# Reordered SP-queue schedule of loads and stores for the software-pipelined expert slot loop

A Trainium2 kernel in raw Bass, reviewed for correctness before it was run.

## The reference

~~~python
import numpy as np
import jax
import jax.numpy as jnp
def _softmax(x, axis=-1):
    return jax.nn.softmax(x, axis=axis)
def _gelu(x):
    return jax.nn.gelu(x, approximate=True)
def _silu(x):
    return jax.nn.silu(x)
def _sigmoid(x):
    return jax.nn.sigmoid(x)
def _layernorm(x, axis=-1, eps=1e-05):
    m = jnp.mean(x, axis=axis, keepdims=True)
    v = jnp.var(x, axis=axis, keepdims=True)
    return (x - m) / jnp.sqrt(v + eps)
def _scatter_add(tgt, idx, src, axis=0):
    return tgt.at[idx].add(src)
def _segment_sum(src, seg, n):
    return jax.ops.segment_sum(src, seg, n)
kernel_name = 'mk_xattn_ffn_d1_seqx_r4_502e00'
def setup_inputs(seed: int=0):
    np.random.seed(seed)
    _w = jnp.asarray
    def _rec_inputs():
        import jax
        import jax.numpy as jnp
        _rk = jax.random.key(seed)
        x = 7.22e-05 + 1 * jax.random.normal(jax.random.fold_in(_rk, 1), (2, 1024, 256), jnp.float32)
        _lenS = 1024 - jax.random.randint(jax.random.fold_in(_rk, 7), (2,), 0, max(1, 1024 // 4) + 1, jnp.int32)
        _lenS2 = 154 - jax.random.randint(jax.random.fold_in(_rk, 8), (2,), 0, max(1, 154 // 4) + 1, jnp.int32)
        _ctx_1024P = jax.random.normal(jax.random.fold_in(_rk, 11), (2, 16, 256), jnp.float32)
        _ctx_1024c = jax.random.dirichlet(jax.random.fold_in(_rk, 511), 0.3 * jnp.ones((16,), jnp.float32), (2, 154))
        _ctx_1024t = jnp.einsum('bsk,bkd->bsd', _ctx_1024c, _ctx_1024P)
        _ctx_1024t = _ctx_1024t * jax.lax.rsqrt(jnp.mean(jnp.square(_ctx_1024t)) + 1e-12) * 0.953939
        ctx_1024 = -1.52775e-05 + 0.999936 * (_ctx_1024t + 0.3 * jax.random.normal(jax.random.fold_in(_rk, 611), (2, 154, 256), jnp.float32))
        _validS = jnp.arange(1024)[None, :] < _lenS[:, None]
        _validS2 = jnp.arange(154)[None, :] < _lenS2[:, None]
        _causal = jnp.tril(jnp.ones((1024, 1024), dtype=bool))
        mask_BxSxS2_bk0 = jnp.logical_not(jnp.broadcast_to(_validS2[:, None, :], (2, 1024, 154)))
        return (x, ctx_1024, mask_BxSxS2_bk0)
    x, ctx_1024, mask_BxSxS2_bk0 = _rec_inputs()
    def _L0_xattn_setup():
        import jax, jax.numpy as jnp
        import numpy as np
        B, TQ, TK, D, ATTN = (16, 128, 512, 256, 256)
        key = jax.random.key(seed)
        k1, k2, k3, k4 = jax.random.split(key, 4)
        dec_out = jax.random.normal(k1, (B, TQ, D), dtype=jnp.float32)
        enc_out = jax.random.normal(k2, (B, TK, D), dtype=jnp.float32)
        enc_mask = jax.random.randint(k3, (B, TQ, TK), 0, 2) == 1
        W_attn = jax.random.normal(k4, (ATTN, 2 * D), dtype=jnp.float32) * (np.sqrt(6.0) * np.sqrt(6.0 / (2 * D + ATTN)))
        return {'dec_out': dec_out, 'enc_out': enc_out, 'enc_mask': enc_mask, 'W_attn': W_attn}
    _L0_xattn_all = _L0_xattn_setup()
    _L0_xattn_in = {k: v for k, v in _L0_xattn_all.items() if k in ('W_attn',)}
    del _L0_xattn_all
    def _L0_ffn_setup():
        import jax, jax.numpy as jnp
        import numpy as np
        D = 256
        H = 256
        E = 8
        K = 2
        I = 2 * 256
        ROUTE_SCALE = 1.0
        key = jax.random.key(seed)
        ks = jax.random.split(key, 12)
        s = lambda *sh: 1.0 / np.sqrt(sh[-1])
        return {'x': jax.random.normal(ks[0], (1, 512, D), jnp.float32), 'gate_w': jax.random.normal(ks[1], (E, D), jnp.float32) * s(E, D), 'w1': jax.random.normal(ks[2], (E, H, D), jnp.float32) * s(H, D), 'b1': jax.random.normal(ks[3], (E, H), jnp.float32) * 0.01, 'w2': jax.random.normal(ks[4], (E, D, H), jnp.float32) * s(D, H), 'b2': jax.random.normal(ks[5], (E, D), jnp.float32) * 0.01, 'w3': jax.random.normal(ks[6], (E, H, D), jnp.float32) * s(H, D), 'b3': jax.random.normal(ks[7], (E, H), jnp.float32) * 0.01, 'sw1': jax.random.normal(ks[8], (I, D), jnp.float32) * s(I, D), 'sw2': jax.random.normal(ks[9], (I, D), jnp.float32) * s(I, D), 'sw3': jax.random.normal(ks[10], (D, I), jnp.float32) * s(D, I)}
    _L0_ffn_all = _L0_ffn_setup()
    _L0_ffn_in = {k: v for k, v in _L0_ffn_all.items() if k in ('gate_w', 'w1', 'b1', 'w2', 'b2', 'w3', 'b3', 'sw1', 'sw2', 'sw3')}
    del _L0_ffn_all
    return {'x': x, 'ctx_1024': ctx_1024, 'mask_BxSxS2_bk0': mask_BxSxS2_bk0, 'L0_xattn_W_attn': _L0_xattn_in['W_attn'], 'L0_ffn_gate_w': _L0_ffn_in['gate_w'], 'L0_ffn_w1': _L0_ffn_in['w1'], 'L0_ffn_b1': _L0_ffn_in['b1'], 'L0_ffn_w2': _L0_ffn_in['w2'], 'L0_ffn_b2': _L0_ffn_in['b2'], 'L0_ffn_w3': _L0_ffn_in['w3'], 'L0_ffn_b3': _L0_ffn_in['b3'], 'L0_ffn_sw1': _L0_ffn_in['sw1'], 'L0_ffn_sw2': _L0_ffn_in['sw2'], 'L0_ffn_sw3': _L0_ffn_in['sw3']}
def reference(x, ctx_1024, mask_BxSxS2_bk0, L0_xattn_W_attn, L0_ffn_gate_w, L0_ffn_w1, L0_ffn_b1, L0_ffn_w2, L0_ffn_b2, L0_ffn_w3, L0_ffn_b3, L0_ffn_sw1, L0_ffn_sw2, L0_ffn_sw3):
    import jax
    import jax.numpy as jnp
    def _L0_xattn_ref(dec_out, enc_out, enc_mask, W_attn):
        import jax, jax.numpy as jnp
        import numpy as np
        B, TQ, TK, D, ATTN = (16, 128, 512, 256, 256)
        attn = jnp.einsum('bqd,bkd->bqk', dec_out, enc_out)
        attn = jnp.where(enc_mask, -jnp.inf, attn)
        attn = jax.nn.softmax(attn, axis=2)
        context = jnp.einsum('bqk,bkd->bqd', attn, enc_out)
        cat = jnp.concatenate([context, dec_out], axis=2)
        output = jnp.einsum('bqf,af->bqa', cat, W_attn)
        return output
    def _L0_ffn_ref(x, gate_w, w1, b1, w2, b2, w3, b3, sw1, sw2, sw3):
        import jax, jax.numpy as jnp
        import numpy as np
        D = 256
        H = 256
        E = 8
        K = 2
        I = 2 * 256
        ROUTE_SCALE = 1.0
        B, S, _ = x.shape
        xt = x.reshape(-1, D)
        logits = xt @ gate_w.T
        scores = jax.nn.softmax(logits.astype(jnp.float32), axis=-1)
        top_vals, idx = jax.lax.top_k(scores, K)
        weights = jnp.take_along_axis(scores, idx, axis=1).astype(x.dtype) * ROUTE_SCALE
        xs = xt[:, None, :] * weights[:, :, None]
        y = jnp.zeros_like(xt)
        for e in range(E):
            mask = (idx == e).astype(x.dtype)
            h = jax.nn.silu(jnp.einsum('tkd,hd->tkh', xs, w1[e]) + b1[e])
            x2 = jnp.einsum('tkh,dh->tkd', h, w2[e]) + b2[e]
            x3 = jnp.einsum('tkd,hd->tkh', xs, w3[e]) + b3[e]
            y = y + jnp.sum(x2 * x3 * mask[:, :, None], axis=1)
        z = jax.nn.silu(xt @ sw1.T) * (xt @ sw2.T) @ sw3.T
        return (y + z).reshape(B, S, D)
    x = x + _L0_xattn_ref(_layernorm(x, axis=-1), ctx_1024, mask_BxSxS2_bk0, L0_xattn_W_attn)
    x = x + _L0_ffn_ref(_layernorm(x, axis=-1), L0_ffn_gate_w, L0_ffn_w1, L0_ffn_b1, L0_ffn_w2, L0_ffn_b2, L0_ffn_w3, L0_ffn_b3, L0_ffn_sw1, L0_ffn_sw2, L0_ffn_sw3)
    return x
_drawn_inputs = setup_inputs
def setup_inputs(seed=0):
    import zlib
    import numpy as np
    out = dict(_drawn_inputs(seed))
    spreads = {}
    factors = {'L0_ffn_gate_w': 2.896, 'L0_ffn_b1': 64.0, 'L0_ffn_b2': 37.698, 'L0_ffn_b3': 64.0}
    for name, (base, spread) in spreads.items():
        noise = np.random.default_rng([zlib.crc32(name.encode()), seed]).standard_normal(out[name].shape)
        drawn = base * np.exp(spread * noise) if base else spread * noise
        out[name] = jnp.asarray(drawn.astype(out[name].dtype))
    for name, factor in factors.items():
        out[name] = (out[name] * factor).astype(out[name].dtype)
    return out
~~~

## The kernel before

This version deadlocked:

~~~text
DeadlockException: Deadlock detected!
simulate(): machine quiescent with 7 timeline(s) still parked — deadlock:
  core 0 I-1156: parked on SemWait { wait: SyncWait { sync_type: semaphore, id: 161, ant_name: Some("s_xin1"), wait_mode: sem_ge_imm, wait_value: Some(32), wait_reg: None }, receive_overhead_ns: 12 }
  core 0 I-2452: parked on SemWait { wait: SyncWait { sync_type: semaphore, id: 172, ant_name: Some("s_y"), wait_mode: sem_ge_reg, wait_value: None, wait_reg: Some("SP_tmp_94") }, receive_overhead_ns: 0 }
  core 0 I-2526: parked on SemWait { wait: SyncWait { sync_type: semaphore, id: 170, ant_name: Some("s_p2"), wait_mode: sem_ge_imm, wait_value: Some(1), wait_reg: None }, receive_overhead_ns: 11 }
  core 0 I-346: parked on SemWait { wait: SyncWait { sync_type: semaphore, id: 173, ant_name: Some("s_yout0"), wait_mode: sem_ge_imm, wait_value: Some(208), wait_reg: None }, receive_overhead_ns: 8 }
  core 0 I-593: parked on SemWait { wait: SyncWait { sync_type: semaphore, id: 163, ant_name: Some("s_xinP"), wait_mode: sem_ge_reg, wait_value: None, wait_reg: Some("Activation_tmp_590") }, receive_overhead_ns: 8 }
  core 0 I-595: parked on DeviceAcquire { device: Engine { engine: Activation, component: WAIT_STAGE }, role: OTHER, parts: DeviceParts { mask: 65535, mode: 0 } }
  core 0 I-596: parked on DeviceAcquire { device: Engine { engine: Activation, component: WAIT_STAGE }, role: OTHER, parts: DeviceParts { mask: 65535, mode: 0 } }
[cut]
~~~

~~~python
import numpy as np
import concourse.bass as bass
from concourse import mybir
from contextlib import ExitStack
F32 = mybir.dt.float32
BF16 = mybir.dt.bfloat16
I32 = mybir.dt.int32
U8 = mybir.dt.uint8
U32 = mybir.dt.uint32
ALU = mybir.AluOpType
ACT = mybir.ActivationFunctionType
AX = mybir.AxisListType
B, S, KEYS, D = 2, 1024, 154, 256
H, E, TOP, I = 256, 8, 2, 512
P = 128
KD = D // P
TILES = B * S // P
G = 4
GROUPS = TILES // G
GT = G * P
IC = I // P
SLOTS = TOP * TILES + E - 1
U = 3
assert SLOTS % U == 0
XR = 8
GR = 4
EPS = 1e-5
FAR = -1e30
ORDER = [("qk", 0), ("pt", 0), ("pv", 0), ("ht", 0)]
ORDER += [("qk", 1), ("s", 0, 0), ("pt", 1), ("s", 0, 1), ("pv", 1), ("s", 0, 2), ("ht", 1)]
ORDER += [("qk", 2), ("s", 0, 3), ("pt", 2), ("zo", 0), ("pv", 2), ("s", 1, 0), ("ht", 2)]
ORDER += [("qk", 3), ("s", 1, 1), ("pt", 3), ("s", 1, 2), ("pv", 3), ("s", 1, 3), ("ht", 3)]
ORDER += [("choose",), ("zo", 1), ("place",)]
ORDER += [("xs", 0), ("s", 2, 0), ("xs", 1), ("s", 2, 1), ("xs", 2), ("s", 2, 2), ("xs", 3), ("s", 2, 3)]
ORDER += [("xs", 4), ("zo", 2), ("xs", 5), ("xs", 6), ("xs", 7)]
ORDER += [("s", 3, 0), ("s", 3, 1), ("s", 3, 2), ("s", 3, 3), ("zo", 3)]
def build(nc, x_in, xt_in, ctx_in, mask_in, wa_in, wb_in, gate_in, w13_in, b13_in, w2_in, b2_in,
          sw1_in, sw2_in, sw3_in, out, xs_dram, ys_dram):
    stack = ExitStack()
    with stack:
        def sb(name, shape, dt=F32):
            return stack.enter_context(nc.sbuf_tensor(name, shape, dt))
        def ps(name, shape, dt=F32):
            return stack.enter_context(nc.psum_tensor(name, shape, dt))
        def sem(name):
            return stack.enter_context(nc.semaphore(name))
        ident = sb("ident", [P, P])
        before = sb("before", [P, P], BF16)
        ones = sb("ones", [P, P], BF16)
        expert8 = sb("expert8", [P, E])
        slot_no = sb("slot_no", [1, SLOTS])
        half = sb("half", [P, G])
        zeros = sb("zeros", [P, D])
        w13 = sb("w13", [P, E, KD, 2 * H])
        w2 = sb("w2", [P, E, KD, D])
        sw1 = sb("sw1", [P, KD, I])
        sw2 = sb("sw2", [P, KD, I])
        sw3 = sb("sw3", [P, IC, D])
        b13 = sb("b13", [P, E, 2 * H])
        b2 = sb("b2", [P, E, D])
        gate = sb("gate", [P, KD, E])
        waT = sb("waT", [P, KD, D])
        wb = sb("wb", [P, KD, D])
        wbT = sb("wbT", [P, KD, D])
        def views(name, sizes, arena=None):
            n = sum(int(np.prod(shape)) for shape in sizes.values())
            arena = arena if arena is not None else sb(name, [P, n])
            found, at = {}, 0
            for key, shape in sizes.items():
                size = int(np.prod(shape))
                ap = arena[:, at:at + size]
                if len(shape) > 1:
                    names = "abcd"[:len(shape)]
                    ap = ap.rearrange(f"p ({' '.join(names)}) -> p {' '.join(names)}", **dict(zip(names, shape)))
                found[key] = ap
                at += size
            return arena, found
        arena, early = views("arena", {
            "ctx": (B, 2, D), "ctxc": (B, 2, D), "ctxT": (B, KD, 2 * P), "ctxcT": (B, KD, 2 * P), "ew": (B, 2, D),
            "xT": (KD, 2, GT), "masked": (G, KEYS), "expd": (G, KEYS), "prob": (G, 2 * P), "probT": (2, GT)})
        _, late = views("arena", {
            "xs": (XR, D), "xin": (U, D), "xinT": (U, KD, P), "u13": (U, 2 * H), "h1": (U, H), "h1T": (U, KD, P),
            "x2": (D,), "y": (U, D), "yg": (GR, TOP, D)}, arena)
        ctx, ctxc, ctxT, ctxcT, ew = (early[k] for k in ("ctx", "ctxc", "ctxT", "ctxcT", "ew"))
        xT, masked, expd, prob, probT = (early[k] for k in ("xT", "masked", "expd", "prob", "probT"))
        xs, xin, xinT, u13, h1, h1T, x2, y, yg = late.values()
        x = sb("x", [P, TILES, D])
        mask = sb("mask", [P, TILES, KEYS], U8)
        h = sb("h", [P, TILES, D])
        hT = sb("hT", [P, GROUPS, KD, GT])
        bstat = sb("bstat", [P, 6])
        wstat = sb("wstat", [P, 6, 6])
        wmean = sb("wmean", [P, 6, 2])
        stat = sb("stat", [P, G, 6])
        mean = sb("mean", [P, 2, G, 2])
        vare = sb("vare", [P, 2, G])
        rstd = sb("rstd", [P, 2, G])
        top = sb("top", [P, G])
        nbias = sb("nbias", [P, G])
        total = sb("total", [P, G])
        scaled = sb("scaled", [P, G])
        rinv = sb("rinv", [P, G])
        gated = sb("gated", [P, 2, GT])
        hz = sb("hz", [P, IC, GT])
        logit = sb("logit", [P, TILES, E])
        best = sb("best", [P, TOP, TILES])
        equal = sb("equal", [P, TILES, E])
        number = sb("number", [P, TILES])
        chosen = sb("chosen", [P, TOP, TILES, E])
        rest = sb("rest", [P, TILES, E])
        expl = sb("expl", [P, TILES, E])
        part = sb("part", [P, TILES, E])
        weight = sb("weight", [P, TOP, TILES])
        lsum = sb("lsum", [P, TILES])
        either = sb("either", [P, TILES + 1, E], BF16)
        count = sb("count", [P, E], I32)
        ntile = sb("ntile", [P, E], I32)
        cum = sb("cum", [P, 4, E // 2 + E])
        base = sb("base", [P, E])
        spot = sb("spot", [P, TILES, E])
        place = sb("place", [P, TOP, TILES])
        place_i = sb("place_i", [P, TOP, TILES], U32)
        ended = sb("ended", [1, SLOTS, E])
        owner_f = sb("owner_f", [1, SLOTS])
        owner = sb("owner", [1, SLOTS], I32)
        pA = ps("pA", [P, G, D])
        pT = ps("pT", [P, 2, 512])
        pZ = ps("pZ", [P, 2, 512])
        pO = ps("pO", [P, G, D])
        pU = [pA[:, 0:2, :].rearrange("p a b -> p (a b)"), pA[:, 2:4, :].rearrange("p a b -> p (a b)"), pT[:, 0, :]]
        pXT = pT[:, 1, 0:KD * P]
        pHT = pZ[:, 0, 0:KD * P]
        p2 = [pZ[:, 1, 0:D], pO[:, 0, :], pO[:, 2, :]]
        s_const = sem("s_const")
        s_sel = sem("s_sel")
        s_x = [sem(f"s_xload{g}") for g in range(GROUPS)]
        s_xT = [sem(f"s_xT{g}") for g in range(2)]
        s_ctx = sem("s_ctx")
        s_ctx0 = sem("s_ctx0")
        s_wa = sem("s_wa")
        s_mask = sem("s_mask")
        s_gate = sem("s_gate")
        s_sw = sem("s_sw")
        s_we = sem("s_we")
        s_fill = sem("s_fill")
        s_center = sem("s_center")
        s_prepT = sem("s_prepT")
        s_prepE = sem("s_prepE")
        s_ewT = sem("s_ewT")
        s_ew = sem("s_ew")
        s_var = sem("s_var")
        s_eps = sem("s_eps")
        s_rstd = sem("s_rstd")
        s_qk = sem("s_qk")
        s_masked = sem("s_masked")
        s_nbias = sem("s_nbias")
        s_exp = sem("s_exp")
        s_prob = sem("s_prob")
        s_pt = sem("s_pt")
        s_ptA = sem("s_ptA")
        s_ptD = sem("s_ptD")
        s_pv = sem("s_pv")
        s_x1 = sem("s_x1")
        s_h = sem("s_h")
        s_ht = sem("s_ht")
        s_hTa = sem("s_hTa")
        s_hTd = sem("s_hTd")
        s_lg = sem("s_lg")
        s_logit = sem("s_logit")
        s_z1 = sem("s_z1")
        s_z2 = sem("s_z2")
        s_gated = sem("s_gated")
        s_hz = sem("s_hz")
        s_zo = sem("s_zo")
        s_zadd = sem("s_zadd")
        s_lmax = sem("s_lmax")
        s_expl = sem("s_expl")
        s_either = sem("s_either")
        s_rank = sem("s_rank")
        s_owner = sem("s_owner")
        s_xs = sem("s_xs")
        s_scat = [sem(f"s_scat{i}") for i in range(XR)]
        s_xin = [sem(f"s_xin{i}") for i in range(U)]
        s_xinP = sem("s_xinP")
        s_xinT = sem("s_xinT")
        s_u = sem("s_u")
        s_u13 = sem("s_u13")
        s_h1 = sem("s_h1")
        s_h1P = sem("s_h1P")
        s_h1T = sem("s_h1T")
        s_p2 = sem("s_p2")
        s_x2 = sem("s_x2")
        s_y = sem("s_y")
        s_yout = [sem(f"s_yout{i}") for i in range(U)]
        s_yg = [sem(f"s_yg{i}") for i in range(GR)]
        s_sum = sem("s_sum")
        s_out = sem("s_out")
        s_dve = sem("s_dve")
        xT_v = xt_in.rearrange("(k p) n -> p k n", p=P)
        x_v = x_in.rearrange("(t p) d -> p t d", p=P)
        xs_v = xs_dram.rearrange("(j p) d -> j p d", p=P)
        ys_v = ys_dram.rearrange("(j p) d -> j p d", p=P)
        out_v = out.rearrange("(t p) d -> t p d", p=P)
        block = stack.enter_context(nc.Block())
        @block.sync
        def _(sp):
            def load_group(g):
                if g >= 2:
                    sp.wait_ge(s_pv, g - 1)
                sp.dma_start(xT[:, :, g % 2, :], xT_v[:, :, g * GT:(g + 1) * GT]).then_inc(s_xT[g % 2], 16)
                sp.dma_start(x[:, g * G:(g + 1) * G, :], x_v[:, g * G:(g + 1) * G, :]).then_inc(s_x[g], 16)
            sp.wait_ge(s_ctx0, 1)
            sp.dma_start(ctx[:, :, 0, :], ctx_in[:, 0:P, :].rearrange("b p d -> p b d")).then_inc(s_ctx, 16)
            sp.dma_start(ctx[0:KEYS - P, :, 1, :], ctx_in[:, P:KEYS, :].rearrange("b p d -> p b d")).then_inc(s_ctx, 16)
            load_group(0)
            sp.dma_start(mask[:], mask_in).then_inc(s_mask, 16)
            sp.dma_start(gate[:], gate_in).then_inc(s_gate, 16)
            load_group(1)
            sp.dma_start(sw1[:], sw1_in).then_inc(s_sw, 16)
            sp.dma_start(sw2[:], sw2_in).then_inc(s_sw, 16)
            sp.dma_start(sw3[:], sw3_in).then_inc(s_sw, 16)
            load_group(2)
            load_group(3)
            sp.wait_ge(s_const, 1)
            sp.dma_start(xs_dram.rearrange("(j p) d -> p j d", p=P),
                         zeros[:].rearrange("p (o d) -> p o d", o=1).to_broadcast([P, SLOTS, D])).then_inc(s_fill, 16)
            sp.dma_start(w13[:], w13_in).then_inc(s_we, 16)
            sp.dma_start(w2[:], w2_in).then_inc(s_we, 16)
            sp.dma_start(b13[:], b13_in.to_broadcast([P, E, 2 * H])).then_inc(s_we, 16)
            sp.dma_start(b2[:], b2_in.to_broadcast([P, E, D])).then_inc(s_we, 16)
            for i in range(XR):
                sp.wait_ge(s_scat[i], 16 * (TOP * TILES // XR))
            def load(j, s):
                sp.dma_start(xin[:, s, :], xs_v[j]).then_inc(s_xin[s], 16)
            def store(j, s):
                sp.wait_ge(s_y, j + 1)
                sp.dma_start(ys_v[j], y[:, s, :]).then_inc(s_yout[s], 16)
            for j in range(U):
                load(j, j)
            def tile(j, s, more):
                if more:
                    sp.wait_ge(s_xinP, j + 1)
                    load(j + U, s)
                store(j, s)
            with sp.Fori(0, SLOTS // U - 1) as n:
                for s in range(U):
                    tile(n * U + s, s, True)
            for s in range(U):
                tile(SLOTS - U + s, s, False)
            for t in range(TILES):
                sp.wait_ge(s_sum, t + 1)
                sp.dma_start(out_v[t], x[:, t, :]).then_inc(s_out, 16)
            sp.wait_ge(s_out, 16 * TILES)
        @block.gpsimd
        def _(pool):
            nc.gpsimd.memset(ctx[:], 0.0).then_inc(s_ctx0, 1)
            nc.gpsimd.memset(ident[:], 0.0).then_inc(s_sel, 1)
            nc.gpsimd.memset(ones[:], 1.0).then_inc(s_sel, 1)
            nc.gpsimd.memset(half[:], -0.5).then_inc(s_sel, 1)
            nc.gpsimd.memset(prob[:], 0.0).then_inc(s_sel, 1)
            nc.gpsimd.memset(either[:], 0.0).then_inc(s_sel, 1)
            nc.gpsimd.memset(cum[:], 0.0).then_inc(s_sel, 1)
            nc.gpsimd.iota(expert8[:], pattern=[[1, E]], base=-E, channel_multiplier=0,
                           allow_small_or_imprecise_dtypes=True).then_inc(s_sel, 1)
            nc.gpsimd.iota(slot_no[:], pattern=[[1, SLOTS]], base=0, channel_multiplier=0,
                           allow_small_or_imprecise_dtypes=True).then_inc(s_sel, 1)
            pool.wait_ge(s_sel, 8)
            nc.gpsimd.affine_select(out=ident[:], in_=ident[:], compare_op=ALU.not_equal, fill=1.0, base=0,
                                    pattern=[[-1, P]], channel_multiplier=1).then_inc(s_sel, 1)
            nc.gpsimd.affine_select(out=before[:], in_=ones[:], compare_op=ALU.is_gt, fill=0.0, base=0,
                                    pattern=[[1, P]], channel_multiplier=-1).then_inc(s_sel, 1)
            nc.gpsimd.memset(zeros[:], 0.0).then_inc(s_const, 1)
            for stage in ORDER:
                if stage[0] in ("qk", "pv"):
                    n = 2 * stage[1] + (stage[0] == "pv")
                    if n == 0:
                        pool.wait_ge(s_sel, 10)
                    pool.wait_ge(s_var, n + 1)
                    nc.gpsimd.tensor_tensor(rstd[:, n % 2, :], vare[:, n % 2, :], half[:], ALU.pow).then_inc(s_rstd, 1)
            pool.wait_ge(s_fill, 16)
            for n in range(TOP * TILES):
                t, k = n // TOP, n % TOP
                pool.wait_ge(s_xs, n + 1)
                nc.gpsimd.indirect_dma_start(
                    out=xs_dram, out_offset=bass.IndirectOffsetOnAxis(ap=place_i[:, k, t:t + 1], axis=0),
                    in_=xs[:, n % XR, :], in_offset=None).then_inc(s_scat[n % XR], 16)
            for s in range(U):
                pool.wait_ge(s_yout[s], 16 * (SLOTS // U))
            for t in range(TILES):
                if t >= GR:
                    pool.wait_ge(s_sum, t - GR + 1)
                for k in range(TOP):
                    nc.gpsimd.indirect_dma_start(
                        out=yg[:, t % GR, k, :], out_offset=None, in_=ys_dram,
                        in_offset=bass.IndirectOffsetOnAxis(ap=place_i[:, k, t:t + 1], axis=0)
                    ).then_inc(s_yg[t % GR], 16)
        @block.scalar
        def _(act):
            act.dma_start(waT[:], wa_in).then_inc(s_wa, 16)
            act.dma_start(wb[:], wb_in).then_inc(s_wa, 16)
            for n, (dst, bank) in enumerate([(ctxT[:, 0], 0), (ctxT[:, 1], 1), (ctxcT[:, 0], 0), (ctxcT[:, 1], 1), (wbT[:], 0)]):
                act.wait_ge(s_prepT, n + 1)
                nc.scalar.activation(dst.rearrange("p k n -> p (k n)"), pT[:, bank, :], ACT.Copy).then_inc(s_prepE, 1)
            for b in range(B):
                act.wait_ge(s_ewT, b + 1)
                nc.scalar.activation(ew[:, b].rearrange("p k n -> p (k n)"), pZ[:, b, :], ACT.Copy).then_inc(s_ew, 1)
            n_s = 0
            for stage in ORDER:
                name, g = stage[0], stage[1] if len(stage) > 1 else None
                if name == "qk":
                    act.wait_ge(s_nbias, g + 1)
                    if g:
                        act.wait_ge(s_prob, g)
                    for i in range(G):
                        nc.scalar.activation(expd[:, i, :], masked[:, i, :], ACT.Exp, bias=nbias[:, i:i + 1],
                                             scale=rstd[:, 0, i:i + 1], accum_out=total[:, i:i + 1]).then_inc(s_exp, 1)
                if name == "pt":
                    act.wait_ge(s_pt, g + 1)
                    if g:
                        act.wait_ge(s_pv, g)
                    nc.scalar.activation(probT[:, 0, :], pT[:, 0, :], ACT.Copy).then_inc(s_ptA, 1)
                if name == "ht":
                    act.wait_ge(s_ht, g + 1)
                    nc.scalar.activation(hT[:, g, 0, :], pT[:, 0, :], ACT.Copy).then_inc(s_hTa, 1)
                if name == "s":
                    act.wait_ge(s_z1, n_s + 1)
                    if n_s >= 2:
                        act.wait_ge(s_hz, n_s - 1)
                    nc.scalar.activation(gated[:, n_s % 2, :], pZ[:, 0, :], ACT.Silu).then_inc(s_gated, 1)
                    n_s += 1
                if name == "choose":
                    act.wait_ge(s_lmax, 1)
                    nc.scalar.activation(expl[:], part[:], ACT.Exp).then_inc(s_expl, 1)
            def xin_copy(j, s):
                act.wait_ge(s_xinP, j + 1)
                nc.scalar.activation(xinT[:, s].rearrange("p k n -> p (k n)"), pXT, ACT.Copy).then_inc(s_xinT, 1)
            xin_copy(0, 0)
            xin_copy(1, 1)
            def tile(j, s, more):
                if more:
                    xin_copy(j + 2, (s + 2) % U)
                act.wait_ge(s_u13, j + 1)
                nc.scalar.activation(h1[:, s, :], u13[:, s, 0:H], ACT.Silu).then_inc(s_h1, 1)
            with act.Fori(0, SLOTS // U - 1) as n:
                for s in range(U):
                    tile(n * U + s, s, True)
            for s in range(U):
                tile(SLOTS - U + s, s, s < U - 2)
        @block.tensor
        def _(pe):
            pe.wait_ge(s_sel, 10)
            pe.wait_ge(s_ctx, 32)
            def turn(dst, src):
                return nc.tensor.transpose(dst, src, ident[:])
            for n, (src, bank) in enumerate([(ctx[:, 0], 0), (ctx[:, 1], 1), (ctxc[:, 0], 0), (ctxc[:, 1], 1), (wb, 0)]):
                if n >= 2:
                    pe.wait_ge(s_prepE, n - 1)
                    pe.wait_ge(s_center, min(n - 1, 3))
                for k in range(KD):
                    for c in range(2):
                        last = turn(pT[:, bank, (2 * k + c) * P:(2 * k + c + 1) * P], src[:, c, k * P:(k + 1) * P])
                last.then_inc(s_prepT, 1)
            pe.wait_ge(s_wa, 32)
            for b in range(B):
                for c in range(2):
                    for k in range(KD):
                        last = nc.tensor.matmul(pZ[:, b, c * D:(c + 1) * D], ctxT[:, b, k, c * P:(c + 1) * P], waT[:, k, :],
                                                start=(k == 0), stop=(k == KD - 1))
                last.then_inc(s_ewT, 1)
            pe.wait_ge(s_prepE, 5)
            pe.wait_ge(s_ew, 2)
            n_s = n_z = 0
            for stage in ORDER:
                name, g = stage[0], stage[1] if len(stage) > 1 else None
                b = g // (GROUPS // B) if g is not None else None
                if name == "qk":
                    pe.wait_ge(s_xT[g % 2], 16 * (g // 2 + 1))
                    if g:
                        pe.wait_ge(s_x1, g)
                    for i in range(G):
                        for k in range(KD):
                            last = nc.tensor.matmul(pA[:, i, 0:KEYS], xT[:, k, g % 2, i * P:(i + 1) * P],
                                                    ctxcT[:, b, k, 0:KEYS], start=(k == 0), stop=(k == KD - 1))
                    last.then_inc(s_qk, 1)
                if name == "pt":
                    pe.wait_ge(s_prob, g + 1)
                    if g:
                        pe.wait_ge(s_logit, g)
                    for c in range(2):
                        for i in range(G):
                            last = turn(pT[:, c, i * P:(i + 1) * P], prob[:, i, c * P:(c + 1) * P])
                    last.then_inc(s_pt, 1)
                if name == "pv":
                    pe.wait_ge(s_ptA, g + 1)
                    pe.wait_ge(s_ptD, g + 1)
                    for i in range(G):
                        cols = slice(i * P, (i + 1) * P)
                        for k in range(KD):
                            nc.tensor.matmul(pA[:, i, :], xT[:, k, g % 2, cols], wbT[:, k, :], start=(k == 0), stop=False)
                        for c in range(2):
                            last = nc.tensor.matmul(pA[:, i, :], probT[:, c, cols], ew[:, b, c, :], start=False, stop=(c == 1))
                    last.then_inc(s_pv, 1)
                if name == "ht":
                    pe.wait_ge(s_h, g + 1)
                    for k in range(KD):
                        for i in range(G):
                            last = turn(pT[:, k, i * P:(i + 1) * P], h[:, g * G + i, k * P:(k + 1) * P])
                    last.then_inc(s_ht, 1)
                    pe.wait_ge(s_hTa, g + 1)
                    pe.wait_ge(s_hTd, g + 1)
                    if g == 0:
                        pe.wait_ge(s_gate, 16)
                    for i in range(G):
                        for k in range(KD):
                            last = nc.tensor.matmul(pT[:, 0, i * E:(i + 1) * E], hT[:, g, k, i * P:(i + 1) * P], gate[:, k, :],
                                                    start=(k == 0), stop=(k == KD - 1))
                    last.then_inc(s_lg, 1)
                if name == "s":
                    c = stage[2]
                    if n_s == 0:
                        pe.wait_ge(s_sw, 48)
                    else:
                        pe.wait_ge(s_gated, n_s)
                    for k in range(KD):
                        last = nc.tensor.matmul(pZ[:, 0, :], sw1[:, k, c * P:(c + 1) * P], hT[:, g, k, :],
                                                start=(k == 0), stop=(k == KD - 1))
                    last.then_inc(s_z1, 1)
                    if n_s:
                        pe.wait_ge(s_hz, n_s)
                    for k in range(KD):
                        last = nc.tensor.matmul(pZ[:, 1, :], sw2[:, k, c * P:(c + 1) * P], hT[:, g, k, :],
                                                start=(k == 0), stop=(k == KD - 1))
                    last.then_inc(s_z2, 1)
                    n_s += 1
                if name == "zo":
                    pe.wait_ge(s_hz, n_s)
                    if n_z:
                        pe.wait_ge(s_zadd, n_z)
                    for i in range(G):
                        for c in range(IC):
                            last = nc.tensor.matmul(pO[:, i, :], hz[:, c, i * P:(i + 1) * P], sw3[:, c, :],
                                                    start=(c == 0), stop=(c == IC - 1))
                    last.then_inc(s_zo, 1)
                    n_z += 1
                if name == "place":
                    pe.wait_ge(s_either, 1)
                    cols = (TILES + 1) * E
                    nc.tensor.matmul(pT[:, 0, 0:cols], before[:], either[:].rearrange("p t e -> p (t e)"), start=True, stop=False)
                    for d in range(1, TILES + 1):
                        last = nc.tensor.matmul(pT[:, 0, d * E:cols], ones[:],
                                                either[:, 0:TILES + 1 - d, :].rearrange("p t e -> p (t e)"),
                                                start=False, stop=(d == TILES))
                    last.then_inc(s_rank, 1)
            pe.wait_ge(s_we, 64)
            pe.wait_ge(s_owner, 1)
            pe.wait_ge(s_zadd, GROUPS)
            def owner_of(j):
                return pe.value_load(owner[0:1, bass.ds(j, 1)], min_val=0, max_val=E - 1)
            def turn_in(j, s, n):
                pe.wait_ge(s_xin[s], n)
                if not isinstance(j, int) or j > 0:
                    pe.wait_ge(s_xinT, j)
                for k in range(KD):
                    last = turn(pXT[:, k * P:(k + 1) * P], xin[:, s, k * P:(k + 1) * P])
                last.then_inc(s_xinP, 1)
            def inner(j, s, old):
                e = owner_of(j)
                pe.wait_ge(s_xinT, j + 1)
                if old:
                    pe.wait_ge(s_u13, j + 1 - U)
                for k in range(KD):
                    last = nc.tensor.matmul(pU[s], xinT[:, s, k, :], w13[:, bass.ds(e, 1), k, :], start=(k == 0), stop=(k == KD - 1))
                last.then_inc(s_u, 1)
            def turn_h1(j, s, old):
                pe.wait_ge(s_h1, j + 1)
                if old:
                    pe.wait_ge(s_h1T, j)
                for k in range(KD):
                    last = turn(pHT[:, k * P:(k + 1) * P], h1[:, s, k * P:(k + 1) * P])
                last.then_inc(s_h1P, 1)
            def outer(j, s, old):
                e = owner_of(j)
                pe.wait_ge(s_h1T, j + 1)
                if old:
                    pe.wait_ge(s_x2, j + 2 - U)
                for k in range(KD):
                    last = nc.tensor.matmul(p2[s], h1T[:, s, k, :], w2[:, bass.ds(e, 1), k, :], start=(k == 0), stop=(k == KD - 1))
                last.then_inc(s_p2, 1)
            turn_in(0, 0, 16)
            turn_in(1, 1, 16)
            def tile(j, s, n, first=False, last=False):
                inner(j, s, not first)
                if not (first and s == 0):
                    turn_h1(j - 1, (s + 2) % U, not (first and s == 1))
                if not (last and s >= 1):
                    turn_in(j + 2, (s + 2) % U, 16 * (n + 1 + (s + 2) // U))
                if not (first and s < 2):
                    outer(j - 2, (s + 1) % U, not first)
            for s in range(U):
                tile(s, s, 0, first=True)
            with pe.Fori(1, SLOTS // U - 1) as n:
                for s in range(U):
                    tile(n * U + s, s, n)
            for s in range(U):
                tile(SLOTS - U + s, s, SLOTS // U - 1, last=True)
            turn_h1(SLOTS - 1, U - 1, True)
            outer(SLOTS - 2, U - 2, True)
            outer(SLOTS - 1, U - 1, True)
        @block.vector
        def _(dve):
            chain = [0]
            def link(ins):
                chain[0] += 1
                ins.then_inc(s_dve, 1)
                dve.wait_ge(s_dve, chain[0])
            V = nc.vector
            dve.wait_ge(s_ctx, 32)
            for n in range(4):
                link(V.bn_stats(wstat[:, n, :], ctx[:, n // 2, n % 2, :]))
            for n in range(4):
                link(V.bn_aggr(wmean[:, n, :], wstat[:, n, :]))
            for n in range(4):
                ins = V.tensor_scalar(ctxc[:, n // 2, n % 2, :], ctx[:, n // 2, n % 2, :], wmean[:, n, 0:1], None, ALU.subtract)
                if n % 2:
                    ins.then_inc(s_center, 1)
            dve.wait_ge(s_wa, 32)
            for n in range(KD):
                link(V.bn_stats(wstat[:, 4 + n, :], wb[:, n, :]))
            for n in range(KD):
                link(V.bn_aggr(wmean[:, 4 + n, :], wstat[:, 4 + n, :]))
            for n in range(KD):
                ins = V.tensor_scalar(wb[:, n, :], wb[:, n, :], wmean[:, 4 + n, 0:1], None, ALU.subtract)
            ins.then_inc(s_center, 1)
            dve.wait_ge(s_sel, 10)
            def variances(g, which):
                for i in range(G):
                    ins = V.bn_stats(stat[:, i, :], x[:, g * G + i, :])
                link(ins)
                for i in range(G):
                    ins = V.bn_aggr(mean[:, which, i, :], stat[:, i, :])
                link(ins)
                V.tensor_scalar(vare[:, which, :], mean[:, which, :, 1], EPS, None, ALU.add).then_inc(s_var, 1)
            n_s = n_z = n_x = 0
            for stage in ORDER:
                name, g = stage[0], stage[1] if len(stage) > 1 else None
                if name == "qk":
                    dve.wait_ge(s_x[g], 16)
                    variances(g, 0)
                    dve.wait_ge(s_qk, g + 1)
                    if g == 0:
                        dve.wait_ge(s_mask, 16)
                    else:
                        dve.wait_ge(s_exp, G * g)
                    link(V.scalar_tensor_tensor(masked[:], mask[:, g * G:(g + 1) * G, :], FAR, pA[:, :, 0:KEYS], ALU.mult, ALU.add))
                    link(V.tensor_reduce(top[:], masked[:], AX.X, ALU.max))
                    dve.wait_ge(s_rstd, 2 * g + 1)
                    V.scalar_tensor_tensor(nbias[:], top[:], -1.0, rstd[:, 0, :], ALU.mult, ALU.mult).then_inc(s_nbias, 1)
                    dve.wait_ge(s_exp, G * (g + 1))
                    link(V.tensor_tensor(scaled[:], total[:], rstd[:, 0, :], ALU.mult))
                    link(V.reciprocal(rinv[:], scaled[:]))
                    if g:
                        dve.wait_ge(s_pt, g)
                    for i in range(G):
                        ins = V.tensor_scalar(prob[:, i, 0:KEYS], expd[:, i, :], rinv[:, i:i + 1], None, ALU.mult)
                    ins.then_inc(s_prob, 1)
                if name == "pt":
                    dve.wait_ge(s_pt, g + 1)
                    if g:
                        dve.wait_ge(s_pv, g)
                    V.tensor_copy(probT[:, 1, :], pT[:, 1, :]).then_inc(s_ptD, 1)
                if name == "pv":
                    dve.wait_ge(s_pv, g + 1)
                    for i in range(G):
                        t = g * G + i
                        ins = V.scalar_tensor_tensor(x[:, t, :], pA[:, i, :], rstd[:, 0, i:i + 1], x[:, t, :], ALU.mult, ALU.add)
                    ins.then_inc(s_x1, 1)
                    dve.wait_ge(s_x1, g + 1)
                    variances(g, 1)
                    dve.wait_ge(s_rstd, 2 * g + 2)
                    for i in range(G):
                        t = g * G + i
                        ins = V.tensor_scalar(h[:, t, :], x[:, t, :], mean[:, 1, i, 0:1], rstd[:, 1, i:i + 1], ALU.subtract, ALU.mult)
                    ins.then_inc(s_h, 1)
                if name == "ht":
                    dve.wait_ge(s_ht, g + 1)
                    V.tensor_copy(hT[:, g, 1, :], pT[:, 1, :]).then_inc(s_hTd, 1)
                    dve.wait_ge(s_lg, g + 1)
                    V.tensor_copy(logit[:, g * G:(g + 1) * G, :].rearrange("p t e -> p (t e)"), pT[:, 0, 0:G * E]).then_inc(s_logit, 1)
                if name == "s":
                    c = stage[2]
                    dve.wait_ge(s_z2, n_s + 1)
                    dve.wait_ge(s_gated, n_s + 1)
                    if c == 0 and n_z:
                        dve.wait_ge(s_zo, n_z)
                    V.tensor_tensor(hz[:, c, :], gated[:, n_s % 2, :], pZ[:, 1, :], ALU.mult).then_inc(s_hz, 1)
                    n_s += 1
                if name == "zo":
                    dve.wait_ge(s_zo, n_z + 1)
                    for i in range(0, G, 2):
                        t = g * G + i
                        ins = V.tensor_tensor(x[:, t:t + 2, :], pO[:, i:i + 2, :], x[:, t:t + 2, :], ALU.add)
                    ins.then_inc(s_zadd, 1)
                    n_z += 1
                if name == "choose":
                    def spread(ap):
                        return ap.rearrange("p (t o) -> p t o", o=1).to_broadcast([P, TILES, E])
                    numbers = expert8[:].rearrange("p (o e) -> p o e", o=1).to_broadcast([P, TILES, E])
                    def pick(k, src):
                        link(V.tensor_reduce(best[:, k, :], src, AX.X, ALU.max))
                        link(V.tensor_tensor(equal[:], src, spread(best[:, k, :]), ALU.is_equal))
                        link(V.tensor_tensor(equal[:], equal[:], numbers, ALU.mult))
                        link(V.tensor_reduce(number[:], equal[:], AX.X, ALU.min))
                        link(V.tensor_tensor(chosen[:, k], numbers, spread(number[:]), ALU.is_equal))
                    dve.wait_ge(s_logit, GROUPS)
                    pick(0, logit[:])
                    link(V.scalar_tensor_tensor(rest[:], chosen[:, 0], FAR, logit[:], ALU.mult, ALU.add))
                    pick(1, rest[:])
                    V.tensor_tensor(either[:, 0:TILES, :], chosen[:, 0], chosen[:, 1], ALU.add).then_inc(s_either, 1)
                    V.tensor_tensor(part[:], logit[:], spread(best[:, 0, :]), ALU.subtract).then_inc(s_lmax, 1)
                    dve.wait_ge(s_expl, 1)
                    link(V.tensor_reduce(lsum[:], expl[:], AX.X, ALU.add))
                    link(V.reciprocal(weight[:, 0, :], lsum[:]))
                    link(V.tensor_tensor(rest[:], expl[:], chosen[:, 1], ALU.mult))
                    link(V.tensor_reduce(lsum[:], rest[:], AX.X, ALU.add))
                    link(V.tensor_tensor(weight[:, 1, :], lsum[:], weight[:, 0, :], ALU.mult))
                if name == "place":
                    dve.wait_ge(s_rank, 1)
                    ranks = pT[:, 0, 0:TILES * E].rearrange("p (t e) -> p t e", e=E)
                    link(V.tensor_scalar(count[:], pT[:, 0, TILES * E:(TILES + 1) * E], float(P - 1), None, ALU.add))
                    link(V.tensor_scalar(ntile[:], count[:], P.bit_length() - 1, None, ALU.logical_shift_right))
                    lo = E // 2
                    link(V.tensor_copy(cum[:, 0, lo:], ntile[:]))
                    for n, d in enumerate((1, 2, 4)):
                        link(V.tensor_tensor(cum[:, n + 1, lo:], cum[:, n, lo:], cum[:, n, lo - d:lo - d + E], ALU.add))
                    link(V.tensor_tensor(base[:], cum[:, 3, lo:], cum[:, 0, lo:], ALU.subtract))
                    link(V.scalar_tensor_tensor(spot[:], base[:].rearrange("p (o e) -> p o e", o=1).to_broadcast([P, TILES, E]),
                                                float(P), ranks, ALU.mult, ALU.add))
                    for k in range(TOP):
                        link(V.tensor_tensor(rest[:], spot[:], chosen[:, k], ALU.mult))
                        link(V.tensor_reduce(place[:, k, :], rest[:], AX.X, ALU.add))
                    link(V.tensor_copy(place_i[:], place[:]))
                    link(V.tensor_tensor(ended[:], cum[0:1, 3, lo:].rearrange("p (o e) -> p o e", o=1).to_broadcast([1, SLOTS, E]),
                                         slot_no[:].rearrange("p (j o) -> p j o", o=1).to_broadcast([1, SLOTS, E]), ALU.is_le))
                    link(V.tensor_reduce(owner_f[:], ended[:], AX.X, ALU.add))
                    V.tensor_scalar(owner[:], owner_f[:], float(E - 1), None, ALU.min).then_inc(s_owner, 1)
                if name == "xs":
                    for n in range(4 * g, 4 * g + 4):
                        t, k = n // TOP, n % TOP
                        if n >= XR:
                            dve.wait_ge(s_scat[n % XR], 16 * (n // XR))
                        V.tensor_scalar(xs[:, n % XR, :], h[:, t, :], weight[:, k, t:t + 1], None, ALU.mult).then_inc(s_xs, 1)
            dve.wait_ge(s_we, 64)
            dve.wait_ge(s_owner, 1)
            def owner_of(j):
                return dve.value_load(owner[0:1, bass.ds(j, 1)], min_val=0, max_val=E - 1)
            def add_b13(j, s, old):
                e = owner_of(j)
                dve.wait_ge(s_u, j + 1)
                if old:
                    dve.wait_ge(s_h1, j + 1 - U)
                    dve.wait_ge(s_y, j + 1 - U)
                V.tensor_tensor(u13[:, s, :], pU[s], b13[:, bass.ds(e, 1), :].rearrange("p o n -> p (o n)"), ALU.add).then_inc(s_u13, 1)
            def h1_copy(j, s):
                dve.wait_ge(s_h1P, j + 1)
                V.tensor_copy(h1T[:, s].rearrange("p k n -> p (k n)"), pHT).then_inc(s_h1T, 1)
            def result(j, s, n):
                e = owner_of(j)
                dve.wait_ge(s_p2, j + 1)
                V.tensor_tensor(x2[:], p2[s], b2[:, bass.ds(e, 1), :].rearrange("p o n -> p (o n)"), ALU.add).then_inc(s_x2, 1)
                if not isinstance(n, int) or n > 0:
                    dve.wait_ge(s_yout[s], 16 * n)
                dve.wait_ge(s_x2, j + 1)
                V.tensor_tensor(y[:, s, :], x2[:], u13[:, s, H:2 * H], ALU.mult).then_inc(s_y, 1)
            def tile(j, s, n, first=False):
                add_b13(j, s, not first)
                if not (first and s == 0):
                    h1_copy(j - 1, (s + 2) % U)
                if not (first and s < 2):
                    result(j - 2, (s + 1) % U, n if s == 2 else n - 1)
            for s in range(U):
                tile(s, s, 0, first=True)
            with dve.Fori(1, SLOTS // U) as n:
                for s in range(U):
                    tile(n * U + s, s, n)
            h1_copy(SLOTS - 1, U - 1)
            result(SLOTS - 2, U - 2, SLOTS // U - 1)
            result(SLOTS - 1, U - 1, SLOTS // U - 1)
            for t in range(TILES):
                dve.wait_ge(s_yg[t % GR], 16 * TOP * (t // GR + 1))
                link(V.tensor_tensor(x[:, t, :], x[:, t, :], yg[:, t % GR, 0, :], ALU.add))
                V.tensor_tensor(x[:, t, :], x[:, t, :], yg[:, t % GR, 1, :], ALU.add).then_inc(s_sum, 1)
def kernel(x, ctx_1024, mask_BxSxS2_bk0, L0_xattn_W_attn, L0_ffn_gate_w, L0_ffn_w1, L0_ffn_b1, L0_ffn_w2, L0_ffn_b2,
           L0_ffn_w3, L0_ffn_b3, L0_ffn_sw1, L0_ffn_sw2, L0_ffn_sw3):
    import concourse.bacc as bacc
    from concourse.bass_utils import run_bass_kernel_spmd
    def chunks(w):
        w = np.asarray(w)
        w = w.reshape(*w.shape[:-2], w.shape[-2] // P, P, w.shape[-1])
        return np.ascontiguousarray(np.moveaxis(w, -2, 0))
    def T(w):
        return np.swapaxes(np.asarray(w), -1, -2)
    flat = np.asarray(x).reshape(B * S, D)
    arrays = {
        "x": flat,
        "xt": T(flat),
        "ctx": ctx_1024,
        "mask": np.moveaxis(np.asarray(mask_BxSxS2_bk0).reshape(TILES, P, KEYS), 1, 0),
        "wa": chunks(T(L0_xattn_W_attn)[:D]),
        "wb": chunks(np.asarray(L0_xattn_W_attn)[:, D:]),
        "gate": chunks(T(L0_ffn_gate_w)),
        "w13": chunks(np.concatenate([T(L0_ffn_w1), T(L0_ffn_w3)], axis=-1)),
        "b13": np.concatenate([np.asarray(L0_ffn_b1), np.asarray(L0_ffn_b3)], axis=-1)[None],
        "w2": chunks(T(L0_ffn_w2)),
        "b2": np.asarray(L0_ffn_b2)[None],
        "sw1": chunks(T(L0_ffn_sw1)),
        "sw2": chunks(T(L0_ffn_sw2)),
        "sw3": chunks(T(L0_ffn_sw3)),
    }
    nc = bacc.Bacc("TRN2", target_bir_lowering=False, num_devices=1)
    args, given = [], {}
    for name, a in arrays.items():
        a = np.ascontiguousarray(a)
        given[f"in_{name}"] = a
        args.append(nc.dram_tensor(f"in_{name}", a.shape, mybir.dt.from_np(a.dtype), kind="ExternalInput").ap())
    out = nc.dram_tensor("out", (B * S, D), F32, kind="ExternalOutput").ap()
    xs_dram = nc.dram_tensor("xs_sorted", (SLOTS * P, D), F32, kind="Internal").ap()
    ys_dram = nc.dram_tensor("ys_sorted", (SLOTS * P, D), F32, kind="Internal").ap()
    build(nc, *args, out, xs_dram, ys_dram)
    r = run_bass_kernel_spmd(nc, [given], core_ids=[0])
    return r.results[0]["out"].reshape(B, S, D)
~~~

## The change

The expert FFN walks 39 sorted slots through a three-deep pipeline: PE transposes a slot's input two tiles ahead and runs its second matmul two tiles behind. The SP queue now follows the same skew. In tile j it refills the input buffer for slot j+3 and then stores the result of slot j-2. The first three tiles are peeled, the middle runs in a `Fori`, and the last three tiles plus two stores drain the pipeline, so no store sits in front of a load that its own result depends on.

~~~diff
--- before.py
+++ after.py
@@ -236,18 +236,23 @@
                 sp.wait_ge(s_y, j + 1)
                 sp.dma_start(ys_v[j], y[:, s, :]).then_inc(s_yout[s], 16)
             for j in range(U):
                 load(j, j)
-            def tile(j, s, more):
-                if more:
+            def tile(j, s, first=False, last=False):
+                if not last:
                     sp.wait_ge(s_xinP, j + 1)
                     load(j + U, s)
-                store(j, s)
-            with sp.Fori(0, SLOTS // U - 1) as n:
+                if not (first and s < 2):
+                    store(j - 2, (s + 1) % U)
+            for s in range(U):
+                tile(s, s, first=True)
+            with sp.Fori(1, SLOTS // U - 1) as n:
                 for s in range(U):
-                    tile(n * U + s, s, True)
+                    tile(n * U + s, s)
             for s in range(U):
-                tile(SLOTS - U + s, s, False)
+                tile(SLOTS - U + s, s, last=True)
+            store(SLOTS - 2, U - 2)
+            store(SLOTS - 1, U - 1)
             for t in range(TILES):
                 sp.wait_ge(s_sum, t + 1)
                 sp.dma_start(out_v[t], x[:, t, :]).then_inc(s_out, 16)
             sp.wait_ge(s_out, 16 * TILES)
~~~

## The check

The check is the build for the chip, then a run in the instruction-level simulator with its race detector on. The run must end, and the outputs must be finite and agree with the reference within bounds. The ways it can end:

A. it passes
B. a data race: two accesses to the same memory (SBUF, PSUM or DRAM) that nothing orders, a PSUM bank conflict among them
C. a semaphore race: a wait that different increments can meet, or an increment or clear that is not ordered with a wait and can change what the wait sees
D. deadlock or hang: instructions wait on each other for ever, whether the build finds the cycle, the simulator stops, or the run times out
E. NaN or inf turns up in an output or on the way
F. wrong values: finite, but they differ from the reference by more than the check allows
G. a read of memory that was never written or still holds another tile's data, or an access out of bounds
H. the build refuses the kernel: no space, an operand or instruction that the hardware rules do not allow, or a check of the builder such as low-precision accumulation
I. the chip stops the program with an error

## The review, before the run

**The earlier cycle.** PE's tile j runs `inner(j)`, `turn_h1(j-1)`, `turn_in(j+2)`, `outer(j-2)`. So `outer(0)` follows `turn_in(4)`, which needs load 4. The old SP issued load 4 only after `store(0)`, which needs `outer(0)`. The new SP issues load 4 in tile 1 and `store(0)` in tile 2, which opens the cycle.

**Steady state.**
- `turn_in(j+2)` needs the load from SP tile j-1. The last store before it is `store(j-4)`, which needs `result(j-4)` in DVE tile j-2 and `outer(j-4)` in PE tile j-2. Both are earlier.
- `inner(j)` needs `xin_copy(j)` from ACT tile j-2, and that needs `turn_in(j)` from PE tile j-2.
- `turn_h1(j-1)` needs `add_b13(j-1)`. The DVE work before it is `result(j-4)`, already fed.
- `outer(j-2)` needs `h1_copy(j-2)` from DVE tile j-1, and `s_x2 >= j-3`, met in DVE tile j-2.

No edge points forward.

**Counts.** `SLOTS` is 39, so there are 13 rounds.
- Loads: 0–2 up front, 3–5 peeled, 6–38 from n=1..11.
- Stores: 0 peeled, 1–33 in the loop, 34–36 in the last tiles, then 37 on slot 1 and 38 on slot 2. Each `s_yout` reaches 208, which is what Pool awaits.
- Slot `(s + 1) % U` is (j-2) mod 3.
- PE's last `turn_in(38)` waits for 16·13 = 208 on `s_xin[2]`, its thirteenth load.
- The DVE tail waits for 192 on slots 1 and 2, met by stores 34 and 35, which do not depend on that tail.

**Buffer reuse.**
- `xin[s]`: the reload waits `s_xinP >= j+1`, so the transpose has read it. One load per semaphore is in flight.
- `y[s]`: `result` waits `s_yout[s] >= 16*n`, with n = slot//3 by `n if s == 2 else n - 1`.
- `xinT`, `h1`, `h1T`: each overwrite follows a later PE completion (`s_xinP`, `s_u` through `s_u13`, `s_p2`).
- `u13`: waits on both readers, `s_h1` and `s_y`.

**PSUM.** `pU` takes pA banks 0 and 1 and pT bank 0. `pXT` is pT bank 1, `pHT` is pZ bank 0, and `p2` is pZ bank 1 and both pO banks. All eight are distinct. Each rewrite waits for its reader: `s_u13`, `s_xinT`, `s_h1T`, `s_x2`. The entry waits `s_owner` and `s_zadd`, plus the earlier `s_hz` and `s_hTd`, release the previous users.

**Arena.** Late views end at 9728 of 10448 floats. `y` (6912–7680) and `yg` (7680–9728) do not overlap. The old attention views are dead by then through the DVE, Pool and SP chain.

**DRAM.** The zero fill precedes the scatters (`s_fill`), all scatters precede the loads (`s_scat`), and all stores precede the gathers (`s_yout`). The slot bound holds: 4096 + 8·127 rows make at most 39 whole slots of 128. Every row of `ys_dram` is written, so the gather reads nothing unset.

**Final sum.** `s_yg` is awaited at 32 per use, `yg` is refilled after `s_sum`, and the output DMA follows `s_sum`.

**Numerics.** Data stays fp32 apart from the exact 0/1 bf16 counting. Centring, softmax scaling, routing weights and the w1/w3 halves match the reference. A near-tie in top-2 is a small risk.

**Least trusted place.** `x2` is a single buffer. In steady state `add_b13` waits on `s_y`, which closes its write-after-read. In the DVE tail, `result(37)` overwrites `x2` after `result(36)` has read it with no such wait, and 38 after 37 likewise. Only VectorE's order covers this. The Trainium skill's page "VectorE: DVE Perf Modes" says the next op starts after the pipe empties, but that one that is not held starts earlier; its stale-data warning concerns reads after writes. A write after a read in one FIFO should therefore be safe, unless the detector demands a semaphore.

A 0.79, B 0.08, C 0.02, D 0.04, E 0.01, F 0.03, G 0.01, H 0.01, I 0.01

Forecast: A

## The result

The version failed with a data race.

~~~text
RaceCondition: Single-core race (core 0)
WRITE(arena) without proper synchronization with prior op READ(arena) which is DVE instruction #411, but this WRITE is only synchronized with DVE instructions through #410.
Prior Instruction I-2341 : DVE TensorTensor wait:S[s_x2]>=R[DVE_tmp_2196] out=[dt.float32@arena_set+6912:[[10448, 128], [1, 256]]] in=[dt.float32@arena_set+6656:[[10448, 128], [1, 256]], dt.float32@arena_set+3840:[[10448, 128], [1, 256]]] op=AluOpType.mult  update:S[s_y]++1
Current Instruction I-2356 : DVE TensorTensor out=[dt.float32@arena_set+6656:[[10448, 128], [1, 256]]] in=[dt.float32@pO_set:[[1024, 128], [1, 256]], dt.float32@b2_set:R[DVE_tmp_2361][[2048, 128], [1, 256]]] op=AluOpType.add  update:S[s_x2]++1
~~~

## The repair

A later version passed the same check. Against the failing version:

~~~diff
--- before.py
+++ after.py
@@ -80,7 +80,7 @@
             "xT": (KD, 2, GT), "masked": (G, KEYS), "expd": (G, KEYS), "prob": (G, 2 * P), "probT": (2, GT)})
         _, late = views("arena", {
             "xs": (XR, D), "xin": (U, D), "xinT": (U, KD, P), "u13": (U, 2 * H), "h1": (U, H), "h1T": (U, KD, P),
-            "x2": (D,), "y": (U, D), "yg": (GR, TOP, D)}, arena)
+            "x2": (U, D), "y": (U, D), "yg": (GR, TOP, D)}, arena)
         ctx, ctxc, ctxT, ctxcT, ew = (early[k] for k in ("ctx", "ctxc", "ctxT", "ctxcT", "ew"))
         xT, masked, expd, prob, probT = (early[k] for k in ("xT", "masked", "expd", "prob", "probT"))
         xs, xin, xinT, u13, h1, h1T, x2, y, yg = late.values()
@@ -671,11 +671,11 @@
             def result(j, s, n):
                 e = owner_of(j)
                 dve.wait_ge(s_p2, j + 1)
-                V.tensor_tensor(x2[:], p2[s], b2[:, bass.ds(e, 1), :].rearrange("p o n -> p (o n)"), ALU.add).then_inc(s_x2, 1)
+                V.tensor_tensor(x2[:, s, :], p2[s], b2[:, bass.ds(e, 1), :].rearrange("p o n -> p (o n)"), ALU.add).then_inc(s_x2, 1)
                 if not isinstance(n, int) or n > 0:
                     dve.wait_ge(s_yout[s], 16 * n)
                 dve.wait_ge(s_x2, j + 1)
-                V.tensor_tensor(y[:, s, :], x2[:], u13[:, s, H:2 * H], ALU.mult).then_inc(s_y, 1)
+                V.tensor_tensor(y[:, s, :], x2[:, s, :], u13[:, s, H:2 * H], ALU.mult).then_inc(s_y, 1)
             def tile(j, s, n, first=False):
                 add_b13(j, s, not first)
                 if not (first and s == 0):
~~~

## Which parts matter

Each of these was run through the same check:

- only the part of the repair at lines 83 to 83 (from `"x2": (D,), "y": (U, D), "yg": (GR, TOP, D)}, arena)`) of the failing version: was refused by the build ("AssertionError: tensor_tensor free size mismatch: AP[0] has 768 elements per partition, AP[1] has 256 elements per partition /   line 514, in build: @block.vector /   line 686, in _: tile(s, s, 0, first=True)")
- only the part of the repair at lines 674 to 674 (from `V.tensor_tensor(x2[:], p2[s], b2[:, bass.ds(e, 1), :].rearrange("p o n`) of the failing version: was refused by the build ("IndexError: too many indices for AP: access pattern is 2-dimensional, but 3 were indexed /   line 514, in build: @block.vector /   line 686, in _: tile(s, s, 0, first=True)")
- only the part of the repair at lines 678 to 678 (from `V.tensor_tensor(y[:, s, :], x2[:], u13[:, s, H:2 * H], ALU.mult).then_`) of the failing version: was refused by the build ("IndexError: too many indices for AP: access pattern is 2-dimensional, but 3 were indexed /   line 514, in build: @block.vector /   line 686, in _: tile(s, s, 0, first=True)")
- the repair without its part at lines 83 to 83 (from `"x2": (D,), "y": (U, D), "yg": (GR, TOP, D)}, arena)`) of the failing version: was refused by the build ("IndexError: too many indices for AP: access pattern is 2-dimensional, but 3 were indexed /   line 514, in build: @block.vector /   line 686, in _: tile(s, s, 0, first=True)")
- the repair without its part at lines 674 to 674 (from `V.tensor_tensor(x2[:], p2[s], b2[:, bass.ds(e, 1), :].rearrange("p o n`) of the failing version: was refused by the build ("AssertionError: tensor_tensor free size mismatch: AP[0] has 768 elements per partition, AP[1] has 256 elements per partition /   line 514, in build: @block.vector /   line 686, in _: tile(s, s, 0, first=True)")
- the repair without its part at lines 678 to 678 (from `V.tensor_tensor(y[:, s, :], x2[:], u13[:, s, H:2 * H], ALU.mult).then_`) of the failing version: was refused by the build ("AssertionError: tensor_tensor free size mismatch: AP[0] has 256 elements per partition, AP[1] has 768 elements per partition /   line 514, in build: @block.vector /   line 686, in _: tile(s, s, 0, first=True)")

## Why

**Where it is.** The race is in the vector engine's code, in lines that the change did not touch. `result` uses one shared buffer, `"x2": (D,)`. Each call first writes it in `V.tensor_tensor(x2[:], p2[s], ...)`. It then reads it in `V.tensor_tensor(y[:, s, :], x2[:], u13[:, s, H:2 * H], ALU.mult).then_inc(s_y, 1)`. The next call's write must come after that read, and `result` itself holds no wait for it.

**Which pair.** In the late arena layout `u13` starts at 3584, `x2` at 6656 and `y` at 6912. The prior instruction reads 6656 and 3840, which is `u13[:, 0, H:]`, and writes 6912, so it is slot 0. Its wait value is in a register, so it comes from the `Fori`. The current write reads `pO_set` at offset 0, which is `p2[1]`, so it is slot 1. Slot 1 results occur only in the loop's `s == 0` tile and in the tail's `result(SLOTS - 2, U - 2, SLOTS // U - 1)`.

The DVE numbering agrees with the tail. The code before the expert loop issues 260 vector operations. By the end of tile 38 there are 39 bias adds, 38 copies and 37 results of two operations each, which is 151 more. The multiply of `result(36)` is therefore #411 and its add is #410. `h1_copy(38)` is #412 and the add of `result(37)` is #413.

**Why the loop is safe and the tail is not.** In tile j, `add_b13` runs `dve.wait_ge(s_y, j + 1 - U)`. With U = 3 this means that results up to j-3 have finished. `result(j-2)` then overwrites what `result(j-3)` read. The wait was written for `u13`, and it also happens to protect `x2`.

The tail has no `add_b13`. The latest of its own operations that the vector engine has waited for is #410, through `dve.wait_ge(s_x2, j + 1)` inside `result(36)`, as the message says. `h1_copy(38)` waits on `s_h1P`, whose chain goes back to `add_b13(38)`. `result(37)` waits for `s_p2 >= 38`; on PE that follows `s_h1T >= 38` and `s_x2 >= 36`. None of these covers #411. The `s_yout` wait stands after the add.

**What the change did.** It reordered only SP's loads and stores. The earlier version stopped in a deadlock, parked on `s_p2` at value 1, so it never got as far as the tail.

**The repair.** `x2` becomes `(U, D)` and both uses index `s`. `result(37)` now writes slot 1, last read by `result(34)`; `add_b13(37)` has already waited `s_y >= 35`. `result(38)` writes slot 2, last read by `result(35)`, which `add_b13(38)` covers with `s_y >= 36`. The overlap is removed and the earlier reader is ordered by an existing wait, so this is a cure. The late views grow to 10240 of 10448 floats and still fit.

Every single part, and every pair of parts, was refused by the build for a shape or index mismatch. The three lines work only together, and the runs do not separate them further.

**Not settled.** By the code, `result(38)` overwriting what `result(37)` read was a second race of the same kind, but the tool message reports only the first. A `dve.wait_ge(s_y, j)` before the add in `result` should also close both (not run).

## On a chip

Nothing shown establishes harm on a chip. The Trainium skill's "VectorE: DVE Perf Modes" measures stale data for a read after a write on this engine, and reports that one intervening DVE operation removes it. Here the reported hazard is a write after a read, with `h1_copy(38)` in between, so probably only the checker objects; that is an inference, not a measurement. The second pair, `result(37)` and `result(38)`, has no vector operation in between.

## The review in hindsight

The review found the exact place. It named the single `x2`, saw that `add_b13` protects it in steady state, and wrote that in the tail `result(37)` overwrites it after `result(36)` "with no such wait". It also named `result(38)`. Yet it forecast A and gave B 0.08.

The step that went wrong is: "A write after a read in one FIFO should therefore be safe, unless the detector demands a semaphore." It answered whether the hardware would tolerate the overlap. The check runs a race detector, and the review left that question open in its last clause, yet weighted its forecast, without evidence, as if the detector accepts program order on one engine as ordering.

The code pointed the other way. `dve.wait_ge(s_y, j + 1 - U)` makes the vector engine wait for its own earlier multiply before its own add rewrites `u13`, which is the same hazard on the same engine. The `link` helper does likewise in `choose` and `place`, where `rest`, `equal` and `lsum` are reused. A kernel that puts a semaphore on such reuse elsewhere gave reason to treat the bare tail as a race.

The rest of the review's tracing, including the opened deadlock cycle, is consistent with the run reaching the tail and with the repair changing nothing in SP.

## What to carry to other kernels

When a software pipeline has a peeled tail, list the waits each loop tile performs and check which of them the tail drops. A wait written for one buffer may be the only thing that protects another.

In raw code checked with a race detector, count a write after a read by two compute instructions on the same engine as unordered unless a wait or an explicit drain covers the reader. A change that cures a deadlock can let the run reach code that the stuck run did not exercise, so review that code as if it were new.
